# A change to a kernel

A Trainium2 kernel in raw Bass. Each change is traced through the code before it is run; then its result is given, and at the end why.

## The inputs

From the reference program:

~~~python
kernel_name = 'mk_seq_preln_d1_jaxref_r8_ab4b14'
~~~

The reference program's inputs, by name, type and shape:

~~~text
L0_attn_x: float32 [4, 1024, 128]
L0_attn_Wq: float32 [128, 128]
L0_attn_Wk: float32 [128, 128]
L0_attn_Wv: float32 [128, 128]
L0_attn_Wo: float32 [128, 128]
L0_attn_W_down_kv: float32 [128, 32]
L0_attn_W_up_k: float32 [32, 128]
L0_attn_W_up_v: float32 [32, 128]
L0_ffn_kernel: bfloat16 [128, 128]
L0_ffn_input_scale: float32 [1]
L0_ffn_kernel_scale: float32 [1]
L0_ffn_bias: bfloat16 [128]
~~~

## The kernel

This version passes the check below. Parts that the changes do not touch are left out, as marked.

~~~python
import concourse.bass as bass
from concourse import mybir
from contextlib import ExitStack
F32 = mybir.dt.float32
BF16 = mybir.dt.bfloat16
I32 = mybir.dt.int32
ALU = mybir.AluOpType
ACT = mybir.ActivationFunctionType
AX = mybir.AxisListType
B, S, D = 4, 1024, 128
H, HD = 16, 8
DL = 32
P = 128
NT = B * S // P
NB = S // P
HG = 4
G = H // HG
CH = 512
VW = HD + 1
SCALE = 1.0 / (float(D) ** 0.5 + 1e-8)
CLAMP = 10000.0
EPS = 1e-5
SCORE_BOUND = 40.0
VALUE_BOUND = 1e16
NORM_LIMIT = (SCORE_BOUND / SCALE) ** 2 / 1.02
PLUS, MINUS = range(2)
NEG, POS = range(2)
NAN_SCALE = 3.0e38 / (464.0 * 464.0)
TABLE = 2 * S - P
PARTS = 3
PRODUCTS = 8
STAGED = 4
STORED = 3
KL = S // 2
KP = S - 2 * P
KN = 2 * KP
def key_cols(v, kc):
    at = KP + (kc - 2) * P if v == 1 else KL + kc * P if kc < 2 else (kc - 2) * P
    return slice(at, at + P)
PIECES = ("early keys", "early queries", "late keys", "late queries")
FIRST_PIECES = ("early queries -", "early keys -", "early queries +", "early keys", "late keys", "late queries")
def pieces_made(b, piece):
    if b == 0:
        return FIRST_PIECES.index(piece) + 1
    return len(FIRST_PIECES) + len(PIECES) * (b - 1) + PIECES.index(piece) + 1
def pieces_out(b, which):
    return 2 * b + (1 if b > 0 else 0)
RSQRT_MAGIC = float(0x5F3759DF)
UNITS = 2 * B
QUADS = UNITS * G * NB
SLOTS = 2 * QUADS
UNIT_QUADS = G * NB
STREAM = 2 * UNIT_QUADS
RING = 4
F32_GROUPS = 1
FIRST_ORDER = (0, 1, 2, 3, 4, 5, 6, 7)
SECOND_ORDER = (4, 5, 6, 7, 2, 3, 0, 1)
ORDERS = [tuple(4 * ((_qh + _i) % 2) + _i // 2 for _i in range(NB)) for _qh in range(2)]
WORK, PV = 7, 6
def place_of(quad):
    unit, rest = divmod(quad, UNIT_QUADS)
    g, i = divmod(rest, NB)
    return unit, g, (ORDERS[unit % 2] if quad >= 2 * NB else SECOND_ORDER if quad >= NB else FIRST_ORDER)[i]
def variant(quad):
    unit, _, kc = place_of(quad)
    r = kc - 4 * (unit % 2)
    if r < 0 or r > 3:
        return (PLUS if r < 0 else MINUS), None
    if r < 2:
        return PLUS, (0, (r + 1) * P, (1 - r) * P)
    return MINUS, (r * P, CH, 2 * P)
FIXED = [0]
for _s in range(SLOTS):
    FIXED.append(FIXED[-1] + (variant(_s // 2)[1] is not None))
FIRST_VALUES = 1
JOBS = [(FIRST_VALUES, "v", 0), (3, "v", 1), (10, "q", 1), (22, "n", 0)]
def is_shared(unit):
    return unit // 2 < B - 1
TAIL_ROWS = [28 if not is_shared(_u) else 34 if _u % 2 else 30 for _u in range(UNITS)]
TAIL_PRODUCTS = [30 if not is_shared(_u) else 36 if _u % 2 else 34 for _u in range(UNITS)]
# ... lines 81 to 92 left out
LOOPED_UNITS = 2 * B
JOB_ORDER = [(_k, _i) for _, _k, _i in JOBS] + [(_k, UNITS + _n) for _n in range(LOOPED_UNITS) for _k in ("proj", "xqT", "y")]
PE_SIDE = {_q: (_k, _i) for _q, _k, _i in JOBS}
DVE_SIDE = {_q + (_q > FIRST_VALUES): (_k, _i) for _q, _k, _i in JOBS}
def build(nc, x, wq, wkT, wvT, wo, wd, wuk, wuv, w8, s_in, s_k, bias, decay_rows, decay_table,
          const_cols, out, qt_dram, kt_dram, qp_dram, kp_dram):
    with ExitStack() as ctx:
        def sb(name, shape, dt=F32):
            return ctx.enter_context(nc.sbuf_tensor(name, shape, dt))
        def sem(name):
            return ctx.enter_context(nc.semaphore(name))
        X = sb("X", [P, 2, NB, D])
# ... lines 105 to 115 left out
        V = sb("V", [P, NT, H, VW])
        probs = sb("probs", [P, RING, HG, CH])
        decay = sb("decay", [P, 2, S])
        pv_out = sb("pv_out", [P, 2, CH])
        o_raw = sb("o_raw", [P, 2, CH])
# ... lines 121 to 123 left out
        OT = sb("OT", [P, 2, CH])
# ... lines 125 to 155 left out
        mv = sb("mv", [P, NB, 2])
        rs = sb("rs", [P, 3, NB])
        stats2 = sb("stats2", [P, 4, 6])
        mv2 = sb("mv2", [P, 4, 2])
        rs2 = sb("rs2", [P, 3, 4])
        tops = sb("tops", [P, 2, B])
        tops_T = sb("tops_T", [B, 2 * P])
        oks = sb("oks", [P, 8])
        ones = sb("ones", [P, 1])
        factors = sb("factors", [1, 2 * S])
        one_row = sb("one_row", [1, P])
        eps = sb("eps", [P, 1])
        unread = sb("unread", [P, 3])
        flag = sb("flag", [1, 1], I32)
        gen = probs[:, :, :, :].rearrange("p r j n -> p (r j n)")
        g_clip, g_dec_s, g_p, g_pT_s = [gen[:, i * S:(i + 1) * S] for i in range(4)]
        g_otok = gen[:, 4 * S:5 * S]
        gen_k = Qs[:, :, :, :, :, :].rearrange("p g t h v n -> p (g t h v n)").bitcast(F32)
        g_table_s = gen_k[:, 0:TABLE]
        g_q, g_k = gen_k[0:HD, 2 * S:3 * S], gen_k[0:HD, 3 * S:4 * S]
        ps = ctx.enter_context(nc.psum_tensor("ps", [P, 8, CH], F32))
# ... lines 177 to 179 left out
        x_in = [sem(f"x_in{b}") for b in range(B)]
        x_quarter = [sem(f"x_quarter{i}") for i in range(2)]
        w_in = sem("w_in")
        eye_in = sem("eye_in")
        fold_in = sem("fold_in")
        wq_in = sem("wq_in")
        factors_in = sem("factors_in")
        factors_ps = sem("factors_ps")
        decay_ready = sem("decay_ready")
        const_in = sem("const_in")
        late_in = sem("late_in")
        dve_step = sem("dve_step")
        pool_step = sem("pool_step")
        tiles_clear = sem("tiles_clear")
        fold_pe = sem("fold_pe")
        fold_act = sem("fold_act")
        v_ones = sem("v_ones")
        stats_ready = sem("stats_ready")
        var_ready = sem("var_ready")
# ... lines 199 to 224 left out
        qk_done = sem("qk_done")
# ... lines 226 to 255 left out
        def halves(name, whole):
            return (sem(name), 1), (whole, UNITS)
# ... lines 258 to 264 left out
        LAST = UNITS - 1
        HALF = CH // 2
# ... lines 267 to 280 left out
        g_norm = sem("g_norm")
        g_otr = sem("g_otr")
        def emptied(kind, i):
            if kind in ("T", "q", "k", "v"):
                return {"T": xnT_ready, "q": q_sb, "k": k_sb, "v": v_sb}[kind], i + 1
            if kind in ("sp", "proj", "xqT", "y"):
                return {"sp": ot_ready, "proj": x1_ready, "xqT": xqT_ready, "y": y_ready}[kind], i + 1
            return {"turn": turned, "n": tops_ready, "flags": oks_ready, "flag": flag_ready}[kind], i + 1
        first_rows, second_rows = slice(0, 4), slice(4, NB)
        FACTOR_BANKS = (1, 2, 3, 5)
        block = ctx.enter_context(nc.Block())
        def rows(unit):
            return slice(unit * CH, (unit + 1) * CH)
        @block.sync
        def _(sp):
            x_t = x.rearrange("(t p) d -> p t d", p=P)
            def load_x(b):
                sp.dma_start(X[:, b % 2, :, :], x_t[:, b * NB:(b + 1) * NB, :]).then_inc(x_in[b], 16)
            sp.dma_start(X[:, 0, 0:2, :], x_t[:, 0:2, :]).then_inc(x_quarter[0], 16)
            sp.dma_start(X[:, 0, 4:NB, :], x_t[:, 4:NB, :]).then_inc(x_in[0], 16)
            sp.dma_start(factors[:, :], decay_rows[:, :]).then_inc(factors_in, 16)
            sp.dma_start(eye[:, :], const_cols[:, 0:P]).then_inc(eye_in, 16)
            sp.dma_start(wq_s[:, :], wq[:, :]).then_inc(wq_in, 16)
            sp.wait_ge(fold_in, 48)
            sp.dma_start(consts[:, :], const_cols[:, P:6 * P + 32 + HD + G]).then_inc(const_in, 16)
            sp.wait_ge(const_in, 16)
            load_x(1)
            sp.dma_start(bias_s[:, :], bias.broadcast_to([P, D])).then_inc(late_in, 16)
            sp.dma_start(scales[:, 0:1], s_in.broadcast_to([P, 1])).then_inc(late_in, 16)
            sp.dma_start(scales[:, 1:2], s_k.broadcast_to([P, 1])).then_inc(late_in, 16)
            def store_keys(b, piece, to, at):
                n = to.stop - to.start
                sp.wait_ge(parts_ready, pieces_made(b, piece))
                for j in range(STORED):
                    rows = slice(PARTS * j, min(PARTS * j + PARTS, PRODUCTS))
                    sp.dma_start(kp_dram[b, :, rows, to], parts[:, 0, j:j + 1, at:at + n]
                                 .broadcast_to([P, rows.stop - rows.start, n])).then_inc(parts_out[0], 16)
            def store_queries(b, piece, qh, signs=slice(0, 2)):
                sp.wait_ge(parts_ready, pieces_made(b, piece))
                cols = slice(signs.start * CH, signs.stop * CH)
                for j in range(STORED):
                    rows = slice(PARTS * j, min(PARTS * j + PARTS, PRODUCTS))
                    sp.dma_start(qp_dram[b, :, rows, qh * S + cols.start:qh * S + cols.stop],
                                 parts[:, 1, 0:rows.stop - rows.start, cols]).then_inc(parts_out[1], 16)
            def load_keys(b, g, cols, count):
                for i in range(2):
                    heads = slice(32 * i + HD * g, 32 * i + HD * g + HD)
                    k_rows = kp_dram[b].rearrange("(t p) r n -> p r t n", t=2)[heads, :, :, :]
                    sp.dma_start(Ks[64 * i:64 * i + 64, g, :, cols],
                                 k_rows.rearrange("d r t n -> (d r) t n")[:, :, cols]).then_inc(count, 16)
            def load_queries(b, g, halves, count):
                cols = slice(halves.start * S, halves.stop * S)
                for i in range(2):
                    heads = slice(32 * i + HD * g, 32 * i + HD * g + HD)
                    q_rows = qp_dram[b].rearrange("(t p) r n -> p r t n", t=2)[heads, :, :, :]
                    sp.dma_start(Qs[64 * i:64 * i + 64, g, :, halves, :, :].rearrange("p t h v n -> p t (h v n)"),
                                 q_rows.rearrange("d r t n -> (d r) t n")[:, :, cols]).then_inc(count, 16)
            def load_first_queries(g, v, count):
                for i in range(2):
                    heads = slice(32 * i + HD * g, 32 * i + HD * g + HD)
                    q_rows = qp_dram[0].rearrange("(t p) r n -> p r t n", t=2)[heads, :, :, :]
                    sp.dma_start(Qs[64 * i:64 * i + 64, g, :, 0, v, :],
                                 q_rows.rearrange("d r t n -> (d r) t n")[:, :, v * CH:(v + 1) * CH]).then_inc(count, 16)
            def stage(b, g):
                for which in range(2):
                    sp.wait_ge(parts_out[which], 16 * STORED * pieces_out(b + 1, which))
                load_keys(b, g, slice(0, KN), stage_in[g])
                load_queries(b, g, slice(0, 2), stage_in[g])
            def store_qk(b):
                cols = slice(b * S, (b + 1) * S)
                sp.wait_ge(k_sb, 2 * b + 2)
                sp.dma_start(kt_dram[:, cols], kT[:, :]).then_inc(kt_out, 16)
                sp.wait_ge(q_sb, 2 * b + 2)
                sp.dma_start(qt_dram[:, cols], qT[:, :]).then_inc(qt_out, 16)
            def load_x1(unit):
                if unit >= 2:
                    sp.wait_ge(stored[unit % 2], 16 * (unit // 2))
                sp.dma_start(X1[:, unit % 2, :].rearrange("p (t d) -> p t d", d=D),
                             x[rows(unit % UNITS), :].rearrange("(t p) d -> p t d", p=P)).then_inc(x1_in[unit % 2], 16)
            def store_result(unit):
                sp.wait_ge(res_ready, unit + 1)
                sp.dma_start(out[rows(unit % UNITS), :].rearrange("(t p) d -> p t d", p=P),
                             X1[:, unit % 2, :].rearrange("p (t d) -> p t d", d=D)).then_inc(stored[unit % 2], 16)
            def gather(group):
                unit, g = divmod(group, G)
                sp.wait_ge(pv_copied, group + 1)
                for j in range(HG):
                    h = HG * j + g
                    sp.dma_start(den[HD * h:HD * h + HD, unit % 2, :],
                                 pv_out[32 * j + HD:32 * j + HD + 1, group % 2, :].rearrange("p (c t) -> p c t", c=HD)
                                 ).then_inc(moved[group % 2], 16)
                    sp.dma_start(o_raw[HD * h:HD * h + HD, unit % 2, :],
                                 pv_out[32 * j:32 * j + HD, group % 2, :]).then_inc(moved[group % 2], 16)
# ... lines 374 to 387 left out
            def late_pieces(g):
                if g == 0:
                    store_keys(0, "late keys", slice(0, KL), 0)
                    store_qk(0)
                elif g == 1:
                    store_queries(0, "late queries", 1)
                    for first in range(F32_GROUPS):
                        stage(0, first)
                    for later in range(F32_GROUPS, G):
                        load_keys(0, later, slice(0, KL), stage_late[later])
                        load_queries(0, later, slice(1, 2), stage_late[later])
# ... lines 399 to 454 left out
        def _(pool):
            steps = [0]
            def chain(ins):
                steps[0] += 1
                ins.then_inc(pool_step, 1)
                pool.wait_ge(pool_step, steps[0])
            nc.gpsimd.memset(V[:, :, :, HD:VW], 1.0).then_inc(v_ones, 1)
            def inverse_std(moments, r):
                var, y, y2 = [r[:, k, :] for k in range(3)]
                chain(nc.gpsimd.tensor_scalar(var, moments[:, :, 1], EPS, None, ALU.add))
                chain(nc.gpsimd.tensor_scalar(y.bitcast(I32), var.bitcast(I32), -0.5, RSQRT_MAGIC, ALU.mult, ALU.add))
                for _ in range(3):
                    chain(nc.gpsimd.tensor_tensor(y2, y, y, ALU.mult))
                    chain(nc.gpsimd.tensor_tensor(y2, y2, var, ALU.mult))
                    chain(nc.gpsimd.tensor_scalar(y2, y2, -0.5, 1.5, ALU.mult, ALU.add))
                    chain(nc.gpsimd.tensor_tensor(y, y, y2, ALU.mult))
            def normalise(b):
                pool.wait_ge(stats_ready, b + 1)
                inverse_std(mv, rs)
                for half in range(2):
                    tiles = slice(4 * half, 4 * half + 4)
                    x4 = X[:, b % 2, tiles, :]
                    mean = mv[:, tiles, 0:1].broadcast_to([P, 4, D])
                    istd = rs[:, 1, tiles].rearrange("p (t o) -> p t o", o=1).broadcast_to([P, 4, D])
                    chain(nc.gpsimd.tensor_tensor(x4, x4, mean, ALU.subtract))
                    nc.gpsimd.tensor_tensor(x4, x4, istd, ALU.mult).then_inc(xn_ready[half], 1)
            def decayed_keys(v, cols, at):
                n = cols.stop - cols.start
                chain(nc.gpsimd.tensor_tensor(rest[:, at:at + n], kT[:, cols], decay[:, 1 - v, cols], ALU.mult))
            def decayed_queries(qh):
                cols = slice(qh * CH, (qh + 1) * CH)
                q2 = qT[:, cols].rearrange("p (o n) -> p o n", o=1).broadcast_to([P, 2, CH])
                chain(nc.gpsimd.tensor_tensor(rest.rearrange("p (v n) -> p v n", v=2), q2, decay[:, :, cols], ALU.mult))
            def split(which, n, at):
                r = rest[:, 0:n]
                to = [parts[:, which, k, at:at + n] for k in range(PARTS)]
                chain(nc.gpsimd.tensor_copy(to[0], r))
                chain(nc.gpsimd.tensor_tensor(r, r, to[0], ALU.subtract))
                chain(nc.gpsimd.tensor_copy(to[1], r))
                chain(nc.gpsimd.tensor_tensor(to[2], r, to[1], ALU.subtract))
                pool.sem_inc(parts_ready, 1)
            def split_queries_of_first_group(v):
                r, q = sq[:, 1, v * CH:(v + 1) * CH], Q0[:, v, :]
                to = [parts[:, 1, k, v * CH:(v + 1) * CH] for k in range(PARTS)]
                chain(nc.gpsimd.tensor_copy(to[0], q))
                chain(nc.gpsimd.tensor_tensor(r, q, to[0], ALU.subtract))
                chain(nc.gpsimd.tensor_copy(to[1], r))
                chain(nc.gpsimd.tensor_tensor(to[2], r, to[1], ALU.subtract))
                pool.sem_inc(parts_ready, 1)
            def stored_before(b, which, more):
                pool.wait_ge(parts_out[which], 16 * STORED * (pieces_out(b, which) + more))
            def early_parts(b):
                pool.wait_ge(k_sb, 2 * b + 2)
                pool.wait_ge(n_ps, b)
                stored_before(b, 0, 0)
                decayed_keys(PLUS, slice(0, 2 * P), 0)
                decayed_keys(MINUS, slice(2 * P, S), 2 * P)
                split(0, S, 0)
                pool.wait_ge(q_sb, 2 * b + 1)
                stored_before(b, 1, 0)
                decayed_queries(0)
                split(1, S, 0)
            def late_keys(b):
                stored_before(b, 0, 1)
                decayed_keys(PLUS, slice(2 * P, KP), 0)
                split(0, KL, 0)
            def late_queries(b):
                pool.wait_ge(q_sb, 2 * b + 2)
                stored_before(b, 1, 2 if b == 0 else 1)
                decayed_queries(1)
                split(1, S, 0)
            def squares(b):
                nc.gpsimd.tensor_tensor(sq[:, 0, :], qT[:, :], qT[:, :], ALU.mult)
                nc.gpsimd.tensor_tensor(sq[:, 1, :], kT[:, :], kT[:, :], ALU.mult).then_inc(sq_ready, 1)
            def to_grid(unit):
                pool.wait_ge(magic_ready, unit + 1)
                chain(nc.gpsimd.tensor_tensor(xs[:, :], xs[:, :], magic[:, :], ALU.add))
                nc.gpsimd.tensor_tensor(xs[:, :], xs[:, :], magic[:, :], ALU.subtract).then_inc(rounded, 1)
            def rows_istd(unit):
                pool.wait_ge(moments_ready, unit + 1)
                inverse_std(mv2, rs2)
                pool.sem_inc(istd_ready, 1)
            def result(unit):
                own = X1[:, unit % 2, :]
                y3 = yb[:, :].rearrange("p (t d) -> p t d", d=D)
                pool.wait_ge(y_ready, unit + 1)
                chain(nc.gpsimd.tensor_tensor(y3, y3, bias_s[:, :].rearrange("p (o d) -> p o d", o=1)
                                              .broadcast_to([P, 4, D]), ALU.add))
                nc.gpsimd.tensor_tensor(own, own, yb[:, :], ALU.add).then_inc(res_ready, 1)
            pool.wait_ge(q0_ready, 2)
            split_queries_of_first_group(MINUS)
            pool.wait_ge(decay_ready, 4)
            pool.wait_ge(k_sb, 2)
            decayed_keys(MINUS, slice(CH, S), 0)
            split(0, CH, 0)
            split_queries_of_first_group(PLUS)
            decayed_keys(PLUS, slice(0, 2 * P), 0)
            decayed_keys(MINUS, slice(2 * P, CH), 2 * P)
            split(0, CH, CH)
            late_keys(0)
            normalise(1)
            late_queries(0)
            squares(0)
            for b in range(B):
                if 0 < b < B - 1:
                    normalise(b + 1)
                if b > 0:
                    result(2 * b - 2)
                    rows_istd(2 * b - 1)
# ... lines 564 to 575 left out
            result(UNITS - 2)
            pool.wait_ge(flag_ready, 1)
            general = pool.value_load(flag[0:1, 0:1], min_val=0, max_val=1)
            with pool.If(general > 0):
                for unit in range(UNITS, 2 * UNITS):
                    rows_istd(unit)
                    to_grid(unit)
                    result(unit)
            with pool.Else():
                pool.nop()
        @block.scalar
        def _(act):
            act.dma_start(X[:, 0, 2:4, :], x.rearrange("(t p) d -> p t d", p=P)[:, 2:4, :]).then_inc(x_quarter[1], 16)
            act.dma_start(wkT_s[:, :], wkT[:, :]).then_inc(w_in, 16)
            act.dma_start(wvT_s[:, :], wvT[:, :]).then_inc(w_in, 16)
            for dst, src in ((wd_s, wd), (wuk_s, wuk), (wuv_s, wuv)):
                act.dma_start(dst[:, :], src[:, :]).then_inc(fold_in, 16)
            def deviation(n, moments, r):
                act.wait_ge(var_ready, n + 1)
                nc.scalar.activation(r[:, 0, :], moments[:, :, 1], ACT.Sqrt, bias=eps[:, :]).then_inc(std_ready, 1)
            act.wait_ge(tiles_clear, 1)
            nc.scalar.activation(unread[:, 0:1], ones[:, :], ACT.Sqrt)
            def spread_factors(half):
                for v in range(2):
                    act.wait_ge(factors_ps, 2 * half + v + 1)
                    nc.scalar.copy(decay[:, v, half * CH:(half + 1) * CH], ps[:, FACTOR_BANKS[2 * half + v], :]
                                   ).then_inc(decay_ready, 1)
            deviation(0, mv[:, first_rows, :], rs[:, :, first_rows])
            spread_factors(0)
            act.wait_ge(fold_pe, 1)
            nc.scalar.copy(wdown_T[:, :], ps[0:DL, 7, 0:D]).then_inc(fold_act, 1)
            act.wait_ge(fold_pe, 2)
            nc.scalar.copy(wk_eff[:, :], ps[:, 6, 0:D]).then_inc(fold_act, 1)
            nc.scalar.copy(wv_eff[:, :], ps[:, 6, D:2 * D]).then_inc(fold_act, 1)
            deviation(1, mv[:, second_rows, :], rs[:, :, second_rows])
            act.wait_ge(tr_ps, 1)
            nc.scalar.copy(xnT[:, 0:CH], ps[:, 4, :]).then_inc(xnT_ready, 1)
            spread_factors(1)
            nc.scalar.activation(unread[:, 1:2], ones[:, :], ACT.Exp, scale=SCALE)
            act.dma_start(wo_s[:, :], wo[:, :]).then_inc(late_in, 16)
            act.dma_start(w8_s[:, :], w8[:, :]).then_inc(late_in, 16)
            act.wait_ge(km0_ready, 2)
            nc.scalar.copy(kT[:, 0:CH], ps[:, 5, :]).then_inc(k_sb, 1)
            act.wait_ge(tr_ps, 2)
            nc.scalar.copy(xnT[:, CH:S], ps[:, 7, :]).then_inc(xnT_ready, 1)
            act.wait_ge(q0_ready, 2)
            nc.scalar.copy(qT[:, 0:CH], ps[:, 6, :]).then_inc(q_sb, 1)
            def second_keys():
                act.wait_ge(km0_ready, 3)
                nc.scalar.copy(kT[:, CH:S], ps[:, 6, :]).then_inc(k_sb, 1)
            for s in range(SLOTS):
                quad, jp = divmod(s, 2)
# ... lines 628 to 633 left out
                bank = 2 * (s % 3)
                nc.scalar.activation(probs[:, quad % RING, 2 * jp:2 * jp + 2, :].rearrange("p j n -> p (j n)"),
                                     ps_all[:, bank * CH:(bank + 2) * CH], ACT.Exp, scale=SCALE).then_inc(exp_done, 1)
                if s == 1:
                    second_keys()
            nc.scalar.activation(unread[:, 2:3], ones[:, :], ACT.Sqrt)
            for half in range(2):
                act.wait_ge(back_ps, half + 1)
                nc.scalar.copy(OT[:, LAST % 2, half_cols[half]], ps[:, 2 + half, 0:HALF]).then_inc(ot_halves[half][0], 1)
            deviation(2, mv2, rs2)
            for half in range(2):
# ... lines 645 to 647 left out
            for half in range(2):
                act.wait_ge(*xqT_ps_halves[half])
                nc.scalar.copy(xqT[:, half_cols[half]],
                               ps[:, 6 + half, :].bitcast(BF16)[:, 0:HALF]).then_inc(xqT_halves[half][0], 1)
            act.wait_ge(flag_ready, 1)
            general = act.value_load(flag[0:1, 0:1], min_val=0, max_val=1)
            with act.If(general > 0):
                for b in range(B):
# ... lines 656 to 659 left out
                    for half in range(2):
                        act.wait_ge(g_otr, 2 * b + half + 1)
                        nc.scalar.copy(OT[:, half, :], ps[:, half, :]).then_inc(ot_ready, 1)
            with act.Else():
                act.nop()
        @block.tensor
        def _(pe):
            def keep_busy(times):
                for _ in range(times):
                    nc.tensor.matmul(ps[:, 0, :], xn2[:, 0:P], xn2[:, :], start=True, stop=True)
            def spread_factors(half):
                for v in range(2):
                    at = v * S + half * CH
                    nc.tensor.matmul(ps[:, FACTOR_BANKS[2 * half + v], :], one_row[:, :], factors[:, at:at + CH],
                                     start=True, stop=True).then_inc(factors_ps, 1)
            pe.wait_ge(tiles_clear, 1)
            keep_busy(8)
            pe.wait_ge(factors_in, 16)
            spread_factors(0)
            pe.wait_ge(w_in, 32)
            pe.wait_ge(fold_in, 48)
            nc.tensor.matmul(ps[0:DL, 7, 0:D], wd_s[:, :], wkT_s[:, :], start=True, stop=False)
            nc.tensor.matmul(ps[0:DL, 7, 0:D], wd_s[:, :], wvT_s[:, :], start=False, stop=True).then_inc(fold_pe, 1)
            keep_busy(2)
            pe.wait_ge(fold_act, 1)
            nc.tensor.matmul(ps[:, 6, 0:D], wdown_T[:, :], wuk_s[:, :], start=True, stop=True)
            nc.tensor.matmul(ps[:, 6, D:2 * D], wdown_T[:, :], wuv_s[:, :], start=True, stop=True).then_inc(fold_pe, 1)
            def transpose_x(n, bank):
                b, half = divmod(n, 2)
                pe.wait_ge(xn_ready[half], b + 1)
                for t in range(4):
                    last = nc.tensor.transpose(bank[:, t * P:(t + 1) * P], X[:, b % 2, 4 * half + t, :], eye[:, :])
                last.then_inc(tr_ps, 1)
            def project_k(n, bank):
                cols = slice(n % 2 * CH, n % 2 * CH + CH)
                pe.wait_ge(xnT_ready, n + 1)
                nc.tensor.matmul(bank, wk_eff[:, :], xnT[:, cols], start=True, stop=True).then_inc(k_ps, 1)
            def project_q(n, bank):
                cols = slice(n % 2 * CH, n % 2 * CH + CH)
                nc.tensor.matmul(bank, wq_s[:, :], xnT[:, cols], start=True, stop=True).then_inc(q_ps, 1)
            def project_v(n, bank):
                for t in range(4):
                    at = n % 2 * CH + t * P
                    last = nc.tensor.matmul(bank[:, t * P:(t + 1) * P], xnT[:, at:at + P], wv_eff[:, :],
                                            start=True, stop=True)
                last.then_inc(v_ps, 1)
            def head_norms(b, bank):
                pe.wait_ge(sq_ready, b + 1)
                for a in range(2):
                    for half in range(2):
                        at = 64 * a + 32 * half
                        last = nc.tensor.matmul(bank[at:at + 32, :], hsum, sq[:, a, half * CH:(half + 1) * CH],
                                                start=True, stop=True)
                last.then_inc(n_ps, 1)
            def turn_tops(bank):
                for a in range(2):
                    last = nc.tensor.transpose(bank[0:B, a * P:(a + 1) * P], tops[:, a, :], eye[:, :])
                last.then_inc(flags_ps, 1)
            def sum_oks(bank):
                nc.tensor.matmul(bank[0:1, 0:1], oks[:, 0:1], ones[:, :], start=True, stop=True).then_inc(flag_ps, 1)
            def spread_sums(unit, bank):
                pe.wait_ge(spread, unit + 1)
                nc.tensor.matmul(bank, same_head, wide[:, :], start=True, stop=True).then_inc(spread_ps, 1)
            def project_o(unit, bank):
                pe.wait_ge(ot_ready, unit + 1)
                for t in range(4):
                    last = nc.tensor.matmul(bank[:, t * P:(t + 1) * P], OT[:, unit % 2, t * P:(t + 1) * P], wo_s[:, :],
                                            start=True, stop=True)
                last.then_inc(proj_ps, 1)
            def transpose_xq(unit):
                pe.wait_ge(xq_ready, unit + 1)
                for t in range(4):
                    last = nc.tensor.transpose(work16[:, t * P:(t + 1) * P], xn2[:, t * P:(t + 1) * P], eye16[:, :])
                last.then_inc(xqT_ps, 1)
            def multiply(unit, bank):
                for t in range(4):
                    last = nc.tensor.matmul(bank[:, t * P:(t + 1) * P], xqT[:, t * P:(t + 1) * P], kq[:, :],
                                            start=True, stop=True)
                last.then_inc(y_ps, 1)
            def turn_group(g, bank, tiles):
                for t in tiles:
                    last = nc.tensor.transpose(bank[:, t * P:t * P + 96 + VW],
                                               pv_out[0:96 + VW, (LAST * G + g) % 2, t * P:(t + 1) * P],
                                               eye[0:96 + VW, 0:96 + VW])
                last.then_inc(turn_ps, 1)
# ... lines 745 to 768 left out
                elif kind == "proj":
                    project_o(i, work)
                elif kind == "xqT":
                    transpose_xq(i)
                else:
                    multiply(i, work)
            pe.wait_ge(eye_in, 16)
            transpose_x(0, ps[:, 4, :])
            pe.wait_ge(wq_in, 16)
            spread_factors(1)
            pe.wait_ge(xnT_ready, 1)
            project_q(0, ps[:, 6, :])
            pe.wait_ge(fold_act, 3)
            pe.wait_ge(decay_ready, 4)
            project_k(0, ps[:, 5, :])
            transpose_x(1, ps[:, 7, :])
            def second_keys():
                pe.wait_ge(q_sb, 1)
                project_k(1, ps[:, 6, :])
            def qk(s):
                quad, jp = divmod(s, 2)
                unit, g, kc = place_of(quad)
                v, b, qh = variant(quad)[0], unit // 2, unit % 2
                for i in range(2):
                    bank = ps[:, 2 * (s % 3) + i, :]
                    if quad < F32_GROUPS * NB:
                        group = slice(32 * (2 * jp + i), 32 * (2 * jp + i) + 32)
                        last = nc.tensor.matmul(bank, K0[group, g, kc * P:(kc + 1) * P], Q0[group, v, :],
                                                start=True, stop=True)
                    else:
                        half = slice(64 * i, 64 * i + 64)
                        last = nc.tensor.matmul(bank, Ks[half, g, jp, key_cols(v, kc)],
                                                Qs[half, g, jp, qh, v, :], start=True, stop=True)
                last.then_inc(qk_done, 1)
            def weigh(quad):
# ... lines 804 to 812 left out
                for j in range(HG):
                    last = nc.tensor.matmul(pv[32 * j:32 * j + VW, :], V[:, unit // 2 * NB + kc, HG * j + g, :],
                                            probs[:, quad % RING, j, :], start=i == 0, stop=i == NB - 1)
                last.then_inc(pv_done, 1)
            for quad in range(QUADS):
# ... lines 818 to 821 left out
                    pe.wait_ge(q0_ready, 1 + variant(quad)[0])
                    pe.wait_ge(km0_ready, 1 if kc < 2 else 2 if kc < 4 else 3)
                elif quad % NB == 0:
                    pe.wait_ge(stage_in[g], 16 * STAGED * (b + 1))
                    if unit == 1 and g >= F32_GROUPS:
                        pe.wait_ge(stage_late[g], 16 * STAGED)
                elif quad == NB + 4:
                    pe.wait_ge(stage_more, 16 * STAGED)
                for s in (2 * quad, 2 * quad + 1):
                    if s == 2:
                        pe.wait_ge(k_sb, 1)
                    if not in_f32:
                        pe.wait_ge(exp_done, s - 2)
                    elif quad > 0:
                        pe.wait_ge(exp_done, 2 * quad - 1)
                    qk(s)
                    if quad >= 2 and s % 2 == in_f32:
                        weigh(quad - 2)
                if quad in PE_SIDE:
# ... lines 841 to 854 left out
            for half in range(2):
                pe.wait_ge(turned, G + half)
                for t in pairs[half]:
                    last = nc.tensor.transpose(ps[:, 2 + half, t % 2 * P:t % 2 * P + P], o_tok[:, t, :], eye[:, :])
                last.then_inc(back_ps, 1)
            for half in range(2):
                pe.wait_ge(*ot_halves[half])
                for t in pairs[half]:
                    last = nc.tensor.matmul(ps[:, 4 + half, t % 2 * P:t % 2 * P + P], OT[:, LAST % 2, t * P:(t + 1) * P],
                                            wo_s[:, :], start=True, stop=True)
                last.then_inc(proj_halves[half][0], 1)
            for half in range(2):
# ... lines 867 to 869 left out
                for t in pairs[half]:
                    last = nc.tensor.transpose(ps[:, 6 + half, :].bitcast(BF16)[:, t % 2 * P:t % 2 * P + P],
                                               xn2[:, t * P:(t + 1) * P], eye16[:, :])
                last.then_inc(xqT_ps_halves[half][0], 1)
                pe.wait_ge(*xqT_halves[half])
                for t in pairs[half]:
                    last = nc.tensor.matmul(ps[:, half, t % 2 * P:t % 2 * P + P], xqT[:, t * P:(t + 1) * P], kq[:, :],
                                            start=True, stop=True)
                last.then_inc(y_ps_halves[half][0], 1)
            pe.wait_ge(flag_ready, 1)
            general = pe.value_load(flag[0:1, 0:1], min_val=0, max_val=1)
            with pe.If(general > 0):
                for b in range(B):
                    with pe.Fori(0, H) as h:
                        i = b * H + h
                        pe.wait_ge(g_in, 32 * (i + 1))
                        for t in range(NB):
                            n = i * NB + t
                            pe.wait_ge(g_scores_free, n + 1)
                            for half in range(2):
                                last = nc.tensor.matmul(ps[:, half, :], g_q[:, t * P:(t + 1) * P],
                                                        g_k[:, half * CH:(half + 1) * CH], start=True, stop=True)
                            last.then_inc(g_scores, 1)
# ... lines 893 to 916 left out
        def _(dve):
            steps = [0]
            def step(ins):
                steps[0] += 1
                ins.then_inc(dve_step, 1)
            def settle():
                dve.wait_ge(dve_step, steps[0])
            def invert_deviation(n, moments, r):
                t, y, var = [r[:, k, :] for k in range(3)]
                step(nc.vector.tensor_scalar(var, moments[:, :, 1], EPS, None, ALU.add))
                dve.wait_ge(std_ready, n + 1)
                step(nc.vector.reciprocal(y, t))
                settle()
                step(nc.vector.tensor_tensor(t, y, y, ALU.mult))
                settle()
                step(nc.vector.scalar_tensor_tensor(out=t, in0=t, scalar=-0.5, in1=var, op0=ALU.mult, op1=ALU.mult))
                settle()
                step(nc.vector.scalar_tensor_tensor(out=y, in0=t, scalar=1.5, in1=y, op0=ALU.add, op1=ALU.mult))
                settle()
            def tile_stats(b, tiles):
                for t in tiles:
                    step(nc.vector.bn_stats(stats[:, t, :], X[:, b % 2, t, :]))
            def tile_moments(tiles):
                settle()
                for t in tiles:
                    step(nc.vector.bn_aggr(mv[:, t, :], stats[:, t, :]))
# ... lines 943 to 947 left out
            def normalise_first(tiles):
                for t in tiles:
                    last = nc.vector.tensor_scalar(X[:, 0, t, :], X[:, 0, t, :], mv[:, t, 0:1], rs[:, 1, t:t + 1],
                                                   ALU.subtract, ALU.mult)
                return last
# ... lines 953 to 968 left out
            def first_keys(g, v, cols, src):
                return nc.vector.scalar_tensor_tensor(out=K0[:, g, cols], in0=src, scalar=rows_of[g],
                                                      in1=decay[:, 1 - v, cols], op0=ALU.mult, op1=ALU.mult)
            def first_queries(v, src):
                nc.vector.tensor_tensor(Q0[:, v, :], src, decay[:, v, 0:CH], ALU.mult).then_inc(q0_ready, 1)
            dve.wait_ge(decay_ready, 2)
            dve.wait_ge(const_in, 16)
            dve.wait_ge(q_ps, 1)
# ... lines 977 to 1011 left out
            def fix(s):
                quad = s // 2
                _, span = variant(quad)
                if span is None:
                    return
                lo, hi, at = span
                bank = 2 * (s % 3)
                own = ps[:, bank:bank + 2, lo:hi]
                factors = consts[:, at:at + hi - lo].rearrange("p (o n) -> p o n", o=1).broadcast_to([P, 2, hi - lo])
                dve.wait_ge(qk_done, s + 1)
                nc.vector.tensor_tensor(own, own, factors, ALU.mult).then_inc(fixed, 1)
            def copy_pv(group):
                dve.wait_ge(pv_done, NB * (group + 1))
                if group >= LAST * G + 2:
                    dve.wait_ge(turn_ps, group - LAST * G - 1)
                elif group >= 2:
                    dve.wait_ge(moved[group % 2], 16 * 2 * HG * (group // 2))
                nc.vector.tensor_copy(pv_out[0:96 + VW, group % 2, :], pv[0:96 + VW, :]).then_inc(pv_copied, 1)
            def invert_sums(unit):
                for i in range(2):
                    dve.wait_ge(moved[i], 16 * 2 * HG * 2 * (unit + 1))
                step(nc.vector.reciprocal(rec[:, :], den[:, unit % 2, :]))
            def widen_sums(unit):
                settle()
                if unit > 0:
                    dve.wait_ge(spread_ps, unit)
                nc.vector.tensor_tensor(wide[:, :].rearrange("p (c t) -> p c t", c=HD),
                                        rec[:, :].rearrange("p (o t) -> p o t", o=1).broadcast_to([P, HD, CH // HD]),
                                        place.rearrange("p (c o) -> p c o", o=1).broadcast_to([P, HD, CH // HD]),
                                        ALU.mult).then_inc(spread, 1)
            def divide_by_sums(unit):
                dve.wait_ge(spread_ps, unit + 1)
                nc.vector.tensor_tensor(OT[:, unit % 2, :], o_raw[:, unit % 2, :], work, ALU.mult).then_inc(ot_ready, 1)
            def residual(unit):
                own = X1[:, unit % 2, :]
                dve.wait_ge(x1_in[unit % 2], 16 * (unit // 2 + 1))
                dve.wait_ge(proj_ps, unit + 1)
                nc.vector.tensor_tensor(own, work, own, ALU.add).then_inc(x1_ready, 1)
            def row_stats(unit):
                dve.wait_ge(x1_ready, unit + 1)
                for t in range(4):
                    step(nc.vector.bn_stats(stats2[:, t, :], X1[:, unit % 2, t * D:(t + 1) * D]))
            def row_moments():
                settle()
                for t in range(4):
                    step(nc.vector.bn_aggr(mv2[:, t, :], stats2[:, t, :]))
                settle()
            def normalise_rows(unit, tiles):
                dve.wait_ge(istd_ready, unit + 1)
                for t in tiles:
                    step(nc.vector.tensor_scalar(xn2[:, t * D:(t + 1) * D], X1[:, unit % 2, t * D:(t + 1) * D],
                                                 mv2[:, t, 0:1], rs2[:, 1, t:t + 1], ALU.subtract, ALU.mult))
            def divide_rows():
                settle()
                step(nc.vector.tensor_scalar(xs[:, :], xn2[:, :], rscales[:, 0:1], None, ALU.mult))
            def grid_of_rows(i):
                settle()
                if i == 0:
                    step(nc.vector.tensor_scalar(magic[:, :].bitcast(I32), xs[:, :].bitcast(I32), 0x7F800000, None,
                                                 ALU.bitwise_and))
                else:
                    nc.vector.tensor_scalar(magic[:, :], magic[:, :], 2.0 ** -6, 1.5 * 2.0 ** 20, ALU.max,
                                            ALU.mult).then_inc(magic_ready, 1)
            def quantise(unit, i):
                if i == 0:
                    dve.wait_ge(rounded, unit + 1)
                    step(nc.vector.scalar_tensor_tensor(out=magic[:, :], in0=xs[:, :], scalar=NAN_SCALE, in1=xs[:, :],
                                                        op0=ALU.mult, op1=ALU.mult))
                else:
                    settle()
                    nc.vector.scalar_tensor_tensor(out=xn2[:, :], in0=magic[:, :], scalar=0.0, in1=xs[:, :], op0=ALU.mult,
                                                   op1=ALU.add).then_inc(xq_ready, 1)
            def divide_rows_by_sums(g, bank, tiles, count):
                rows = bank.rearrange("p (t j r) -> p t j r", t=4, j=HG)[:, tiles, :, 0:VW]
                n = tiles.stop - tiles.start
                dve.wait_ge(turn_ps, count)
                step(nc.vector.reciprocal(rec_tok[:, tiles, :], rows[:, :, :, HD]))
                settle()
                heads = o_tok[:, tiles, :].rearrange("p t (j g d) -> p t j g d", j=HG, g=G)[:, :, :, g, :]
                nc.vector.tensor_tensor(heads, rows[:, :, :, 0:HD],
                                        rec_tok[:, tiles, :].rearrange("p t (j o) -> p t j o", o=1)
                                        .broadcast_to([P, n, HG, HD]), ALU.mult).then_inc(turned, 1)
            def empty_work(kind, i):
                half = i % 2
# ... lines 1096 to 1193 left out
                    quantise(unit, 1)
            def lateness(unit):
                return 0 if not is_shared(unit) else 1 + unit % 2
            for quad in range(QUADS):
                unit, at = divmod(quad, UNIT_QUADS)
                b = unit // 2
                fix(2 * quad)
                fix(2 * quad + 1)
                if quad == 0:
                    dve.wait_ge(decay_ready, 4)
                    dve.wait_ge(k_ps, 2)
                    first_keys(0, MINUS, slice(CH, S), ps[:, 6, :]).then_inc(km0_ready, 1)
                if quad % NB == 1 and quad > NB:
                    copy_pv(quad // NB - 1)
                if quad in DVE_SIDE:
                    empty_work(*DVE_SIDE[quad])
                if b < B - 1:
                    prepare_rows(b + 1, quad % STREAM)
                if b < B - 2:
# ... lines 1213 to 1217 left out
            def finish(unit):
                residual(unit)
                for at in range(13, 28):
                    tail(unit, at, 0)
                empty_work("xqT", unit)
                empty_work("y", unit)
# ... lines 1224 to 1311 left out
_INS = ['L0_attn_x', 'L0_attn_Wq', 'L0_attn_Wk', 'L0_attn_Wv', 'L0_attn_Wo', 'L0_attn_W_down_kv', 'L0_attn_W_up_k',
        'L0_attn_W_up_v', 'L0_ffn_kernel', 'L0_ffn_input_scale', 'L0_ffn_kernel_scale', 'L0_ffn_bias']
_TURNED = ('L0_attn_Wk', 'L0_attn_Wv')
# ... lines 1315 to 1330 left out
def kernel(**inputs):
# ... lines 1332 to 1345 left out
    args = [nc.dram_tensor(n, a.shape, mybir.dt.from_np(a.dtype), kind="ExternalInput").ap() for n, a in arrays.items()]
    out = nc.dram_tensor("out", (B * S, D), F32, kind="ExternalOutput").ap()
    qt_dram = nc.dram_tensor("qt_dram", (P, B * S), F32, kind="Internal").ap()
    kt_dram = nc.dram_tensor("kt_dram", (P, B * S), F32, kind="Internal").ap()
    qp_dram = nc.dram_tensor("qp_dram", (B, P, PRODUCTS, 2 * S), BF16, kind="Internal").ap()
    kp_dram = nc.dram_tensor("kp_dram", (B, P, PRODUCTS, KN), BF16, kind="Internal").ap()
# ... lines 1352 to 1355 left out
~~~

## The check

Each version is built for the chip and then run in the instruction-level simulator with its race detector on. The run must end, and the outputs must be finite and agree with the reference within bounds. A version can fail by a data race, a semaphore race, a deadlock, NaN or inf, wrong values, a read of memory that it has not written, or a refusal by the build. The simulator fills memory that was never written with NaN and refuses most reads of bytes that still belong to an earlier tile. The race detector takes semaphore waits and drains, with what follows from them, as order. Queue order serves between TensorE's matmuls and transposes, except in the row-tile case below; on another engine it does not order a compute instruction's write after an earlier compute instruction's read, whatever the distance. It also counts as data races, when nothing orders them, two engines on one PSUM bank and 32-partition quadrant, reads included; two matmuls from different row tiles of one tiling mode into one bank and quadrant; and two Pool instructions in which different Q7 cores both read or both write the same 16 partitions, the cores being counted from each operand's start partition. A wait on an engine's compute instruction covers its earlier compute instructions. Most reads of SBUF or PSUM bytes last written under another tensor's name are refused, padding included.

## Change 1, to the kernel above

~~~diff
--- before.py
+++ after.py
@@ -162,7 +162,7 @@
         tops_T = sb("tops_T", [B, 2 * P])
         oks = sb("oks", [P, 8])
         ones = sb("ones", [P, 1])
-        factors = sb("factors", [1, 2 * S])
+        factors = probs[0:1, 3, :, :].rearrange("p j n -> p (j n)")
         one_row = sb("one_row", [1, P])
         eps = sb("eps", [P, 1])
         unread = sb("unread", [P, 3])
@@ -186,6 +186,7 @@
         factors_in = sem("factors_in")
         factors_ps = sem("factors_ps")
         decay_ready = sem("decay_ready")
+        decay_in = sem("decay_in")
         const_in = sem("const_in")
         late_in = sem("late_in")
         dve_step = sem("dve_step")
@@ -287,7 +288,7 @@
                 return {"sp": ot_ready, "proj": x1_ready, "xqT": xqT_ready, "y": y_ready}[kind], i + 1
             return {"turn": turned, "n": tops_ready, "flags": oks_ready, "flag": flag_ready}[kind], i + 1
         first_rows, second_rows = slice(0, 4), slice(4, NB)
-        FACTOR_BANKS = (1, 2, 3, 5)
+        FACTORS = ((0, 0), (1, 0), (0, 1))
         block = ctx.enter_context(nc.Block())
         def rows(unit):
             return slice(unit * CH, (unit + 1) * CH)
@@ -303,6 +304,7 @@
             sp.dma_start(wq_s[:, :], wq[:, :]).then_inc(wq_in, 16)
             sp.wait_ge(fold_in, 48)
             sp.dma_start(consts[:, :], const_cols[:, P:6 * P + 32 + HD + G]).then_inc(const_in, 16)
+            sp.dma_start(decay[:, 1, CH:S], decay_rows[:, S + CH:2 * S].broadcast_to([P, CH])).then_inc(decay_in, 16)
             sp.wait_ge(const_in, 16)
             load_x(1)
             sp.dma_start(bias_s[:, :], bias.broadcast_to([P, D])).then_inc(late_in, 16)
@@ -543,7 +545,7 @@
                 nc.gpsimd.tensor_tensor(own, own, yb[:, :], ALU.add).then_inc(res_ready, 1)
             pool.wait_ge(q0_ready, 2)
             split_queries_of_first_group(MINUS)
-            pool.wait_ge(decay_ready, 4)
+            pool.wait_ge(decay_ready, 3)
             pool.wait_ge(k_sb, 2)
             decayed_keys(MINUS, slice(CH, S), 0)
             split(0, CH, 0)
@@ -551,6 +553,7 @@
             decayed_keys(PLUS, slice(0, 2 * P), 0)
             decayed_keys(MINUS, slice(2 * P, CH), 2 * P)
             split(0, CH, CH)
+            pool.wait_ge(decay_in, 16)
             late_keys(0)
             normalise(1)
             late_queries(0)
@@ -595,13 +598,13 @@
                 nc.scalar.activation(r[:, 0, :], moments[:, :, 1], ACT.Sqrt, bias=eps[:, :]).then_inc(std_ready, 1)
             act.wait_ge(tiles_clear, 1)
             nc.scalar.activation(unread[:, 0:1], ones[:, :], ACT.Sqrt)
-            def spread_factors(half):
-                for v in range(2):
-                    act.wait_ge(factors_ps, 2 * half + v + 1)
-                    nc.scalar.copy(decay[:, v, half * CH:(half + 1) * CH], ps[:, FACTOR_BANKS[2 * half + v], :]
-                                   ).then_inc(decay_ready, 1)
+            def spread_factors(i):
+                v, half = FACTORS[i]
+                act.wait_ge(factors_ps, i + 1)
+                nc.scalar.copy(decay[:, v, half * CH:(half + 1) * CH], ps[:, 1 + i, :]).then_inc(decay_ready, 1)
             deviation(0, mv[:, first_rows, :], rs[:, :, first_rows])
             spread_factors(0)
+            spread_factors(1)
             act.wait_ge(fold_pe, 1)
             nc.scalar.copy(wdown_T[:, :], ps[0:DL, 7, 0:D]).then_inc(fold_act, 1)
             act.wait_ge(fold_pe, 2)
@@ -610,7 +613,7 @@
             deviation(1, mv[:, second_rows, :], rs[:, :, second_rows])
             act.wait_ge(tr_ps, 1)
             nc.scalar.copy(xnT[:, 0:CH], ps[:, 4, :]).then_inc(xnT_ready, 1)
-            spread_factors(1)
+            spread_factors(2)
             nc.scalar.activation(unread[:, 1:2], ones[:, :], ACT.Exp, scale=SCALE)
             act.dma_start(wo_s[:, :], wo[:, :]).then_inc(late_in, 16)
             act.dma_start(w8_s[:, :], w8[:, :]).then_inc(late_in, 16)
@@ -667,20 +670,20 @@
             def keep_busy(times):
                 for _ in range(times):
                     nc.tensor.matmul(ps[:, 0, :], xn2[:, 0:P], xn2[:, :], start=True, stop=True)
-            def spread_factors(half):
-                for v in range(2):
-                    at = v * S + half * CH
-                    nc.tensor.matmul(ps[:, FACTOR_BANKS[2 * half + v], :], one_row[:, :], factors[:, at:at + CH],
-                                     start=True, stop=True).then_inc(factors_ps, 1)
+            def spread_factors(i):
+                at = FACTORS[i][0] * S + FACTORS[i][1] * CH
+                nc.tensor.matmul(ps[:, 1 + i, :], one_row[:, :], factors[:, at:at + CH], start=True,
+                                 stop=True).then_inc(factors_ps, 1)
             pe.wait_ge(tiles_clear, 1)
             keep_busy(8)
             pe.wait_ge(factors_in, 16)
             spread_factors(0)
+            spread_factors(1)
             pe.wait_ge(w_in, 32)
             pe.wait_ge(fold_in, 48)
             nc.tensor.matmul(ps[0:DL, 7, 0:D], wd_s[:, :], wkT_s[:, :], start=True, stop=False)
             nc.tensor.matmul(ps[0:DL, 7, 0:D], wd_s[:, :], wvT_s[:, :], start=False, stop=True).then_inc(fold_pe, 1)
-            keep_busy(2)
+            spread_factors(2)
             pe.wait_ge(fold_act, 1)
             nc.tensor.matmul(ps[:, 6, 0:D], wdown_T[:, :], wuk_s[:, :], start=True, stop=True)
             nc.tensor.matmul(ps[:, 6, D:2 * D], wdown_T[:, :], wuv_s[:, :], start=True, stop=True).then_inc(fold_pe, 1)
@@ -775,11 +778,9 @@
             pe.wait_ge(eye_in, 16)
             transpose_x(0, ps[:, 4, :])
             pe.wait_ge(wq_in, 16)
-            spread_factors(1)
             pe.wait_ge(xnT_ready, 1)
             project_q(0, ps[:, 6, :])
             pe.wait_ge(fold_act, 3)
-            pe.wait_ge(decay_ready, 4)
             project_k(0, ps[:, 5, :])
             transpose_x(1, ps[:, 7, :])
             def second_keys():
@@ -1200,7 +1201,7 @@
                 fix(2 * quad)
                 fix(2 * quad + 1)
                 if quad == 0:
-                    dve.wait_ge(decay_ready, 4)
+                    dve.wait_ge(decay_ready, 3)
                     dve.wait_ge(k_ps, 2)
                     first_keys(0, MINUS, slice(CH, S), ps[:, 6, :]).then_inc(km0_ready, 1)
                 if quad % NB == 1 and quad > NB:
~~~

### Trace

1. The hunks, in order.
 - `factors` stops being its own tensor and becomes row 0 of `probs` slot 3, flattened to [1, HG*CH] = [1, 2048].
 - A semaphore `decay_in` is added.
 - `FACTOR_BANKS = (1, 2, 3, 5)` becomes `FACTORS = ((0,0),(1,0),(0,1))`, with banks `1 + i` = 1, 2, 3.
 - SP gains a broadcast DMA of `decay_rows[:, S + CH:2 * S]` into `decay[:, 1, CH:S]`.
 - Pool waits for `decay_ready` 3 instead of 4, and for `decay_in` 16 before `late_keys(0)`.
 - ACT copies items 0 and 1, later item 2, into `decay`.
 - PE issues items 0 and 1, then item 2 where `keep_busy(2)` stood.
 - PE loses the old `spread_factors(1)` call and `pe.wait_ge(decay_ready, 4)`.
 - DVE in quad 0 waits for `decay_ready` 3.

2. Shape and name of `factors`. The width is 4*512 = 2048 = 2*S, so the DMA from `decay_rows[:, :]` fits. The largest `at` is item 1: 1*1024 + 0 = 1024, reading 1024:1536. Item 2 reads 512:1024. The bytes are written and read as tensor `probs`, so no foreign name is involved. The moving operand sits on partition 0, like `one_row`.

3. Does an exponential overwrite the factors while they are needed? Slot 3 is first written by the activation of quad 3, s = 6. Before its slot loop ACT runs `act.wait_ge(factors_ps, i + 1)` with i = 2, so all three matmuls that read `factors` are complete. PE itself passed `pe.wait_ge(factors_in, 16)`, so the DMA write is ordered as well. `weigh(3)` reads slot 3 only after its quad's activation. The aliasing closes on `factors_ps` 3.

4. Counts. `factors_ps` goes 1, 2, 3 and ACT waits for 1, 2, 3. `decay_ready` ends at 3, and the printed waits are 2 (DVE), 3 (Pool) and 3 (DVE). No printed wait for 4 remains. Unprinted parts of the prologue cannot be inspected for one.

5. Readers of `decay`. DVE's `wait_ge(decay_ready, 2)` now covers items (0,0) and (1,0), both halves 0:CH, as `first_queries` needs for either v. In quad 0, `first_keys(0, MINUS, slice(CH, S), ...)` reads `decay[:, 1 - 1, CH:S]`, item 2, after `decay_ready` 3. Pool's `decayed_keys(MINUS, CH:S)` reads the same half after 3. `decayed_keys(PLUS, 0:256)` reads `decay[:, 1, 0:256]`, item 1. The first printed reader of `decay[:, 1, CH:S]` is `late_keys(0)`, columns 256 to 768 of v = 1, which follows `pool.wait_ge(decay_in, 16)`. `decayed_queries(1)` comes later on Pool and falls under that wait too.

6. The new DMA. `decay_in` has a single user and count 16, so another DMA cannot fill its count. Source [1, 512] broadcast to [128, 512] has the form of `bias.broadcast_to([P, D])`. A DMA source may repeat. ACT writes no longer touch `decay[:, 1, CH:S]`, so no write meets it.

7. PE start. Item 2 writes bank 3 after the fold matmuls in bank 7. No printed earlier user of bank 3 exists. ACT reads bank 3 in `spread_factors(2)`, which stands after the ACT copy that increments `xnT_ready` to 1. Dropping `keep_busy(2)` removes only writes to bank 0.

8. The removed `pe.wait_ge(decay_ready, 4)`. It stood before `project_k(0, ps[:, 5, :])` and held PE until ACT had read banks 1, 2, 3 and 5. Bank 5 no longer carries factors, so `project_k` needs no such wait. The other three banks are rewritten by `qk`: s = 0 uses `2 * (0 % 3) + i` = banks 0 and 1, s = 1 uses banks 2 and 3, s = 2 uses 4 and 5. What now orders ACT's reads of 1, 2 and 3 before these?

9. Banks 1 and 2. Quad 0 has kc = 0, variant PLUS = 0, so PE waits for `q0_ready` 1 and `km0_ready` 1. DVE passed `decay_ready` 2 before producing `q0_ready`. That implies ACT's reads of bank 1 (item 0) and bank 2 (item 1) are complete. These two banks close transitively.

10. Bank 3. Its reader is ACT's item 2, marked by `decay_ready` 3. PE's waits before `qk(1)`, in order, are `tiles_clear`, `factors_in`, `w_in`, `fold_in`, `fold_act` 1, `eye_in`, `xn_ready[0]`, `wq_in`, `xnT_ready` 1, `fold_act` 3, `xnT_ready` 1 again, `xn_ready[1]`, then `q0_ready` 1 and `km0_ready` 1. On ACT, `fold_act` 3, `std_ready` 2 behind `xn_ready[1]`, and `xnT_ready` 1 are all incremented before the bank 3 copy, so none covers it. For s = 1 neither exponential wait applies: `in_f32` holds and `quad > 0` is false. The `k_sb` 1 wait is taken only at s == 2.

11. Could the DVE chain cover bank 3? `q0_ready` rests on `decay_ready` 2, `const_in` and `q_ps` 1. `km0_ready` 1 rests on `k_ps` 1, a PE event. After the bank 3 copy, ACT's next engine increment is `k_sb`, itself waiting for `km0_ready` 2. DVE's printed wait for `decay_ready` 3 is inside quad 0 after `fix(0)` and `fix(1)`, too late for `qk(1)`. Lines 977 to 1011 are left out and might hold another ACT wait; the printed lines show none.

12. The two accesses are ACT reading `ps[:, 3, :]` and PE writing `ps[:, 3, :]` with `qk(1)`, all four quadrants. The Trainium skill's PSUM page says that a TensorE write and a ScalarE read in one bank and quadrant together raise a collision and are not arbitrated by hardware, so a semaphore is needed. If the write came first, `decay[:, 0, CH:S]` would also take scores instead of factors.

13. Weighing. Aliasing, counts, the DMA-loaded half and banks 1 and 2 all close. Bank 3 stays open: the deleted wait was the only printed order between the ACT copy and `qk(1)`. Even if the copy usually finishes earlier in time, a detector that goes by waits should report it. The forecast is a data race on PSUM bank 3, with an unseen DVE wait as the remaining doubt.

Verdict before the run: it fails with a data race (chance of passing: 22 in 100).

### Result

The version failed with a data race.

~~~text
PsumBankConflict: PSUM bank conflict (core 0): PE WRITE(ps) and the earlier Activation READ(ps) both use PSUM bank 3, partitions 0-31, and nothing orders them: the earlier instruction is Activation instruction #16 and engine PE is only synchronized with Activation instructions through #15.
Prior Instruction I-1668 : ACT TensorCopy wait:S[factors_ps]>=3 out=[dt.float32@decay_set+512:[[2048, 128], [1, 512]]] in=[dt.float32@ps_set+1536:[[4096, 128], [1, 512]]]  update:S[decay_ready]++1
Current Instruction I-3216 :  PE Matmult out=[dt.float32@ps_set+1536:[[4096, 128], [1, 512]]] in=[dt.float32@Qs_set+787456:[[8192, 32], [1, 512]], dt.float32@Qs_set+786432:[[8192, 32], [1, 128]]] start_tensor_calc=True stop_tensor_calc=True tile_size=(32, 128) tile_position=(96, 0)  update:S[qk_done]++1
~~~

## Trying a fix

Steps 10 and 13 found this: Activation #16 is the `decay_ready` 3 copy, while PE is synchronized only through #15. I-3216, tile position (96, 0), is `qk(1)`'s second matmul. A PE wait at `s == 1` supplies the order without holding `project_k(0, ...)` again.

~~~diff
--- before.py
+++ after.py
@@ -830,4 +830,6 @@
                     pe.wait_ge(stage_more, 16 * STAGED)
                 for s in (2 * quad, 2 * quad + 1):
+                    if s == 1:
+                        pe.wait_ge(decay_ready, 3)
                     if s == 2:
                         pe.wait_ge(k_sb, 1)
~~~

The wait puts ACT's bank 3 read, and the factor matmul from another row tile before it, ahead of `qk(1)`. It cannot deadlock: item 2 is issued earlier on PE, and the ACT copy needs only `factors_ps` 3 and `tr_ps` 1, both already issued. Count 3 is the last increment. Left-out readers of `decay[:, 1, CH:S]`, waits for 4 or early writes to `probs` remain the main risk. Chance of passing: 85 in 100.

The patched version passed the check.

The pass confirms that the wait orders `qk(1)` after ACT's copy; the patched version was not run on a chip. It cures the fault and gives up only overlap of `qk(1)` with that copy. Before `project_k(0, ...)` it would hold that too. "the ACT copy needs only `factors_ps` 3 and `tr_ps` 1" is false: ACT's program also passes `fold_pe` 2 and `var_ready` 2 first.

## Why change 1 failed

The rule, in the check's description and on the Trainium skill's PSUM page, is that two engines may not be unordered on one bank and quadrant. In the passing kernel `pe.wait_ge(decay_ready, 4)` gave that order.

A chip would be exposed too: an overlap raises `PSUM_COLLISION` and can return wrong data, and an early write would put scores into `decay[:, 0, CH:S]`. Whether timing brings them together is not run.

The trace in hindsight. The forecast was right, and by the real cause. Step 10 decided it. Step 8 had found the deleted wait, and step 9 rightly closed banks 1 and 2 through `q0_ready` and `decay_ready` 2.

Step 11 rested partly on left-out DVE lines, and step 4 on an unprinted prologue. The message settles the first: no unseen wait carried the order to the bank 3 copy. The pass of the patched version shows that the check found nothing wrong with the `factors` alias, the counts or the `decay_in` load.

To carry over. When a wait that covered several PSUM banks is removed because one bank is no longer used, recheck every other bank it covered: find the next access to each by another engine and an order to it from the last access before it, by that instruction's own increment or by one on a later compute instruction or drain of its engine, not by an earlier one.
